# A change to a kernel

A Trainium2 kernel in raw Bass. Each change is traced through the code before it is run; then its result is given, and at the end why.

## The inputs

From the reference program:

~~~python
kernel_name = 'mk_macaron_d1_jaxref_r8_fdc081'
_drawn_inputs = setup_inputs
def setup_inputs(seed: int=0):
    np.random.seed(seed)
    _w = jnp.asarray
    def _L0_attn_setup():
        import jax, jax.numpy as jnp
        import numpy as np
        EMBED_DIM = 128
        NUM_HEADS = 16
        HEAD_DIM = EMBED_DIM // NUM_HEADS
        MASKED = True
        key = jax.random.key(seed)
        ks = jax.random.split(key, 9)
        B, S, E = (4, 256, EMBED_DIM)
        sc = 1.0 / np.sqrt(E)
        return {'x': jax.random.normal(ks[0], (B, S, E), jnp.float32), 'wq': jax.random.normal(ks[1], (E, E), jnp.float32) * sc, 'bq': jax.random.normal(ks[2], (E,), jnp.float32) * 0.02, 'wk': jax.random.normal(ks[3], (E, E), jnp.float32) * sc, 'bk': jax.random.normal(ks[4], (E,), jnp.float32) * 0.02, 'wv': jax.random.normal(ks[5], (E, E), jnp.float32) * sc, 'bv': jax.random.normal(ks[6], (E,), jnp.float32) * 0.02, 'wo': jax.random.normal(ks[7], (E, E), jnp.float32) * sc, 'bo': jax.random.normal(ks[8], (E,), jnp.float32) * 0.02}
    _L0_attn_in = _L0_attn_setup()
    def _L0_ffn_setup():
        import jax, jax.numpy as jnp
        import numpy as np
        N_EXP = 8
        TOP_K = 2
        CAPACITY_FACTOR = 1.25
        key = jax.random.key(seed)
        ks = jax.random.split(key, 5)
        B, T, D = (4, 128, 128)
        H = 4 * D
        E = N_EXP
        x = jax.random.normal(ks[0], (B, T, D), jnp.float32)
        gate_w = jax.random.normal(ks[1], (D, E), jnp.float32) * 0.02
        c_fc = jax.random.normal(ks[2], (E, D, H), jnp.float32) * 0.02
        fc_bias = jnp.zeros((E, 1, H), jnp.float32)
        c_proj = jax.random.normal(ks[3], (E, H, D), jnp.float32) * 0.02
        proj_bias = jnp.zeros((E, 1, D), jnp.float32)
        return dict(x=x, gate_w=gate_w, c_fc=c_fc, fc_bias=fc_bias, c_proj=c_proj, proj_bias=proj_bias)
    _L0_ffn_in = _L0_ffn_setup()
    _d = {'L0_attn_x': _L0_attn_in['x'], 'L0_attn_wq': _L0_attn_in['wq'], 'L0_attn_bq': _L0_attn_in['bq'], 'L0_attn_wk': _L0_attn_in['wk'], 'L0_attn_bk': _L0_attn_in['bk'], 'L0_attn_wv': _L0_attn_in['wv'], 'L0_attn_bv': _L0_attn_in['bv'], 'L0_attn_wo': _L0_attn_in['wo'], 'L0_attn_bo': _L0_attn_in['bo'], 'L0_ffn_gate_w': _L0_ffn_in['gate_w'], 'L0_ffn_c_fc': _L0_ffn_in['c_fc'], 'L0_ffn_fc_bias': _L0_ffn_in['fc_bias'], 'L0_ffn_c_proj': _L0_ffn_in['c_proj'], 'L0_ffn_proj_bias': _L0_ffn_in['proj_bias']}
    _x0 = _d['L0_attn_x']
    _d['L0_attn_x'] = jax.random.normal(jax.random.fold_in(jax.random.key(seed), 1), (4, 1024, 128), dtype=_x0.dtype)
    del _x0
    return _d
def setup_inputs(seed=0):
    import zlib
    import numpy as np
    out = dict(_drawn_inputs(seed))
    spreads = {'L0_ffn_fc_bias': (0.0, 0.452), 'L0_ffn_proj_bias': (0.0, 0.1)}
    factors = {'L0_attn_bq': 8.0, 'L0_attn_bk': 8.0, 'L0_attn_bo': 2.694}
    for name, (base, spread) in spreads.items():
        noise = np.random.default_rng([zlib.crc32(name.encode()), seed]).standard_normal(out[name].shape)
        drawn = base * np.exp(spread * noise) if base else spread * noise
        out[name] = jnp.asarray(drawn.astype(out[name].dtype))
    for name, factor in factors.items():
        out[name] = (out[name] * factor).astype(out[name].dtype)
    return out
~~~

## The kernel

This version passes the check below. Parts that the changes do not touch are left out, as marked.

~~~python
import concourse.bass as bass
from concourse import mybir
from contextlib import ExitStack
def macaron_block_kernel(nc, x, wq, bq, wk, bk, wv, bv, wo, bo, gate_w, c_fc, fc_bias, c_proj, proj_bias, out):
    f32, bf16, i32 = mybir.dt.float32, mybir.dt.bfloat16, mybir.dt.int32
    ALU, ACT, AX = mybir.AluOpType, mybir.ActivationFunctionType, mybir.AxisListType
    P = 128
    B, S, D = x.shape
    N = B * S
    E, _, F = c_fc.shape
    FB = F // P
    T = S // P
    NT = N // P
    NH, DH = 16, D // 16
    TOPK = 2
    CAP = int(1.25 * N * TOPK / E)
    CT = CAP // P
    EPS = 1e-5
    NEG = -3.0e38
    ROW = D + 4
    C_ID, C_P0, C_P1 = D, D + 1, D + 2
    SKIP = 1.0e6
    HS = 4
    NG = NH // HS
# ... lines 25 to 31 left out
    UNITS = [(1, k) for k in range(T)] + [(0, k) for k in range(T // 2)]
    NU = len(UNITS)
# ... lines 34 to 38 left out
    def unit_queries(u, last=False):
# ... lines 40 to 46 left out
    HB = T // 2
# ... lines 48 to 55 left out
        for _, segs, row, col in full:
            for pair in range(2):
                MUNITS.append((hf, pair, segs, row, col, False))
        for segs, row, col in ends:
            for pair in range(2):
                MUNITS.append((hf, pair, segs, row, col, False))
        for pair in range(2):
# ... lines 63 to 85 left out
    LAG = 2
    PTS = LAG + 2
    U_MA = 8
    def bank_uses(first, final):
        uses = []
        for g in range(NG):
# ... lines 92 to 110 left out
            if g == 2 and not first:
                uses.append("r_rk")
            uses.append(("ctx1", g))
# ... lines 114 to 125 stand in the diff
    k_stack = nc.dram_tensor("k_stack", [B * NH * KS, S], bf16, kind="Internal").ap()
    max_rows = nc.dram_tensor("max_rows", [2 * 3 * HS, HALF], bf16, kind="Internal").ap()
    whole = ExitStack()
    with whole:
# ... lines 130 to 133 left out
        def sem(name):
            return whole.enter_context(nc.semaphore(name))
        sb = maker(whole)
        two_banks = [whole.enter_context(nc.psum_tensor(f"banks{i}", [P, 2, 512], f32)) for i in range(4)]
        bank = [two_banks[i // 2][:, i % 2, :] for i in range(8)]
        ident = sb("ident", [P, P])
        identb = sb("identb", [P, P], bf16)
        before = sb("before", [P, P], bf16)
        onesb = sb("onesb", [P, P], bf16)
        zero = sb("zero", [P, CT * ROW])
# ... lines 144 to 157 left out
        window = sb("window", [P, E], i32)
# ... lines 159 to 165 left out
        bv_r, bo_r = sb("bv_r", [P, P]), sb("bo_r", [P, P])
# ... lines 167 to 195 left out
        scattered = [sem("scattered")]
        rows_free = sem("rows_free")
# ... lines 198 to 203 stand in the diff
        def wait_apart(eng, s, n):
            wait(eng, s, n)
            if not isinstance(n, int):
                eng.sem_inc(passed, 1)
        def pairs(eng, count, body):
            body(0, 0)
            body(0, 1)
            if count > 1:
                with eng.Fori(1, count) as h:
                    body(h, 0)
                    body(h, 1)
# ... lines 215 to 330 left out
        def router_scatter(pool, buf, n):
            k, t = divmod(n, T)
            nc.gpsimd.indirect_dma_start(bucket[:, :], bass.IndirectOffsetOnAxis(ap=row_ix[buf][:, k, t:t + 1], axis=0),
                                         rows[buf][:, t, :], None, bounds_check=E * 4 * CAP - 1,
                                         oob_is_err=False).then_inc(scattered[buf], 16)
        WINDOW_STEPS = 3
        def router_windows(dve, s, at):
# ... lines 338 to 345 left out
            nc.vector.tensor_tensor(is_used[:], slot_of[:, None, :].broadcast_to([P, E, CT]),
                                    total[:, :, None].broadcast_to([P, E, CT]), ALU.is_lt).then_inc(s, 1)
        def row_of(table, e):
# ... lines 349 to 368 stand in the diff
                pw = sbe(f"pw{tag}", [P, CT])
# ... lines 370 to 375 stand in the diff
                def _(sp):
# ... lines 377 to 397 stand in the diff
                        t0, n = CHUNKS[g]
                        if g == 0:
                            pe.wait_ge(rows_ld[q], 16 * use + 16)
# ... lines 401 to 447 left out
                def _(act):
                    def gelus(h, q):
                        e = 2 * h + q
                        for cc, (t0, n) in enumerate(CHUNKS):
# ... lines 452 to 455 left out
                            wait(act, y_full, c - 1)
                            for b in range(FB):
                                act.wait_ge(h_full, FB * c + b + 1)
# ... lines 459 to 464 stand in the diff
                        t0, n = CHUNKS[g]
                        dve.wait_ge(t_full, NC * e + g + 1)
                        if g == 0:
# ... lines 468 to 486 stand in the diff
                        step.end()
                    def weighted(e, q, cc):
# ... lines 489 to 493 left out
                        nc.vector.tensor_tensor(y, y_bank[par][:, 0:n * P].rearrange("p (t d) -> p t d", d=D),
                                                bpj[q][:, None, :].broadcast_to([P, n, D]), ALU.add).then_inc(y_done, 1)
                        dve.wait_ge(y_done, c + 1)
# ... lines 497 to 503 stand in the diff
                            if more:
# ... lines 505 to 511 left out
                    with nc.vector.Fori(1, E // 2 - 1) as h:
                        expert(2 * h, 0, h, True)
# ... lines 514 to 538 stand in the diff
                             "gap_ok", "exp_ok", "rk_full", "place_ok", "a_eq", "a_num", "b_hot", "table_full", "slot_ok",
                             "d_chain"))
        got = [[sem(f"got{i}{g}") for g in range(NC)] for i in range(2)]
# ... lines 542 to 548 left out
        with ExitStack() as part:
# ... lines 550 to 595 left out
# ... lines 596 to 602 stand in the diff
                    sp.dma_start(w_up[q][:], c_fc[e]).then_inc(w1_ld[q], 16)
                    sp.dma_start(w_dn[q][:], c_proj[e].rearrange("(b p) d -> p b d", p=P)).then_inc(w1_ld[q], 16)
                    sp.dma_start(b_dn[q][:], proj_bias[e].broadcast_to([P, D])).then_inc(w1_ld[q], 16)
# ... lines 606 to 688 left out
            def _(dve):
# ... lines 690 to 699 left out
                nc.vector.memset(zero[:], 0.0).then_inc(s_zero, 1)
# ... lines 701 to 707 stand in the diff
# ... lines 708 to 892 left out
                def numbers(c):
                    act.wait_ge(a_eq, c + 1)
                    for t in range(U):
                        i = nc.scalar.activation(a_tok[c][:, t, :, 1, :], a_one[c][:, t, :, :], ACT.Copy,
                                                 scale=float(c * U + t))
                    i.then_inc(a_num, 1)
# ... lines 899 to 917 left out
            def _(pe):
# ... lines 919 to 925 stand in the diff
# ... lines 926 to 1021 left out
                with nc.tensor.Fori(1, E // 2 - 1) as h:
                    expert(2 * h, 0, h, True)
# ... lines 1024 to 1029 stand in the diff
        qa_ld = [sem(f"qa_ld{i}") for i in range(2)]
        qb_ld = [sem(f"qb_ld{i}") for i in range(2)]
        kp_ld = [sem(f"kp_ld{i}") for i in range(NG)]
        max_ld = [[sem(f"max_ld{hf}{i}") for i in range(2)] for hf in range(2)]
        max_st, x1_ld, x2_ld, x2_st, x2_bias, stack_st = (
            sem(n) for n in ("max_st", "x1_ld", "x2_ld", "x2_st", "x2_bias", "stack_st"))
# ... lines 1036 to 1041 stand in the diff
        l_chain = [sem(f"l_chain{i}") for i in range(2)]
        f_chain, f_var, f_rstd, f_norm, q0_st, k0_st, st_full, st_evac = (
            sem(n) for n in ("f_chain", "f_var", "f_rstd", "f_norm", "q0_st", "k0_st", "st_full", "st_evac"))
        y_got = [sem(f"y_got{i}") for i in range(2)]
        y_scaled, y_first, x1_ok, x1_st, y_ix = (sem(n) for n in ("y_scaled", "y_first", "x1_ok", "x1_st", "y_ix"))
        with ExitStack() as part:
# ... lines 1048 to 1054 left out
            o_sb = sba("o_sb", [P, S])
# ... lines 1056 to 1065 stand in the diff
            n_st = sba("n_st", [P, T, 6])
# ... lines 1067 to 1076 left out
            m_rows = [sba(f"m_rows{i}", [MR, P], bf16) for i in range(2)]
# ... lines 1078 to 1083 stand in the diff
                def __init__(self, b, kind):
                    self.b, self.kind = b, kind
                    self.first, self.final = kind == "first", kind == "final"
                    uses = {"first": FIRST_USES, "mid": MID_USES, "final": LAST_USES}[kind]
                    if self.first:
                        base = len(PRO)
                    else:
# ... lines 1091 to 1096 stand in the diff
                    return PRO_BANK[name]
                return c_bank
            def is_last(b, g):
                return b == B - 1 and g == NG - 1
# ... lines 1101 to 1121 left out
            def _(sp):
# ... lines 1123 to 1130 left out
                def step(bt, g):
# ... lines 1132 to 1155 left out
                    if not (bt.final and g >= 2):
# ... lines 1157 to 1159 left out
                        load_q(qa[p], nb, ng, qa_ld[p])
# ... lines 1161 to 1166 stand in the diff
                def move(use, hf, b, g, k):
# ... lines 1168 to 1177 left out
                def store_stacks(b):
                    wait_apart(sp, split_ok, 4 * (b + 1))
                    for stack, tiles, order in ((q_stack, parts[0], Q_PART), (k_stack, parts[1], K_PART)):
                        for c, j in enumerate(order):
                            dst = stack[bass.ds(b * NH * KS, NH * KS), :].rearrange("(h c d) n -> c h d n", h=NH, d=DH)[c]
# ... lines 1183 to 1189 stand in the diff
                sp.dma_start(x1[:], xf[0:S, :].rearrange("(t p) d -> p t d", p=P)).then_inc(x1_ld, 16)
# ... lines 1191 to 1201 left out
                sweep(nc.sync, step)
# ... lines 1203 to 1210 stand in the diff
                    (kind, k), same = slot_before(entry, more)
# ... lines 1212 to 1270 left out
                def bank_free(use):
                    wait(pe, c_evac, use)
# ... lines 1273 to 1278 left out
                def turn(use, src, half, to=c_bank):
                    if to is c_bank:
                        bank_free(use)
                    for t in range(4):
                        i = nc.tensor.transpose(to[:, t * P:(t + 1) * P], src(4 * half + t), ident[:])
                    i.then_inc(c_full, 1)
# ... lines 1285 to 1310 left out
                def out_task(at, name, call):
                    to = bank_of(at, name)
                    if name in ("o_t0", "o_t1"):
                        turn(at[name], lambda t: ctx[:, t, :], int(name[-1]), to)
                    elif name in ("o_p0", "o_p1"):
                        by_token(at[name], ctxT, woT, int(name[-1]), to, at[name])
                    elif name in ("r_t0", "r_t1"):
                        if to is c_bank or name == "r_t0":
                            bank_free(at[name])
                        router_transpose(pe, call, 0, int(name[-1]), to, c_full)
                    elif name == "r_lg":
                        bank_free(at[name])
                        router_logits(pe, to, c_full)
                    else:
                        bank_free(at[name])
                        router_ranks(pe, call, to, c_full)
                def step(bt, g):
# ... lines 1328 to 1332 left out
                    for u in range(NU):
# ... lines 1334 to 1337 left out
                        for pair in range(2):
                            slot_free(("score", 2 * u + pair), n, more, first)
                            score(par, g, n, u, pair)
                            if pair == 1:
                                if u >= LAG:
                                    values(par, n, u - LAG)
                                elif not first:
                                    values(1 - par, n - 1, NU - LAG + u)
# ... lines 1346 to 1351 stand in the diff
                            context(at[("ctx0", g - 1)], n - 1, 0)
# ... lines 1353 to 1366 left out
                        if u == NU - 1 and not is_last(b, g):
# ... lines 1368 to 1379 stand in the diff
                            src = rows_l[:, t, 0:D] if half == 0 else rows[0][:, HB + t, 0:D]
                            i = nc.tensor.transpose(c_bank[:, t * P:(t + 1) * P], src, ident[:])
                    elif name[:4] == "r_lg":
                        pe.wait_ge(c_evac, tail_at[f"r_t{half}"] + 1)
                        for t in ts:
                            i = nc.tensor.matmul(c_bank[:, (t - half * HB) * E:(t - half * HB + 1) * E],
                                                 xT[:, t * P:(t + 1) * P], gate[:], start=True, stop=True)
                    else:
# ... lines 1388 to 1399 stand in the diff
                    pe.wait_ge((part_one, rest_ok, split_ok)[j], 2 * half + which + 1)
# ... lines 1401 to 1433 left out
                        max_rows_of(pro_at[("max1", 0)], 0, 0)
# ... lines 1435 to 1444 stand in the diff
            @block.scalar
            def _(act):
# ... lines 1447 to 1475 left out
                def out_take(at, name):
                    half = int(name[-1])
                    dst = ctxT if name[0] == "o" else xT
                    take(at[name], dst[:, half * 512:half * 512 + 512], bank_of(at, name))
# ... lines 1480 to 1554 left out
                def late_exp(half):
# ... lines 1556 to 1565 stand in the diff
            def _(dve):
                def reduce(n, m, slot):
                    last = n == NG * B - 1
# ... lines 1569 to 1673 left out
                def out_task(at, name, b):
                    call = b
                    if name in ("o_p0", "o_p1"):
                        add_out(at, name, b)
                    elif name == "r_lg":
                        dve.wait_ge(c_full, at[name] + 1)
                        held["step"] = router_top2(dve, bank_of(at, name), call * ROUTER_STEPS + 2, c_evac, at[name] + 1)
                    elif name == "r_rk":
                        dve.wait_ge(c_full, at[name] + 1)
                        router_rank(bank_of(at, name), c_evac, held["step"])
                def step(bt, g):
# ... lines 1685 to 1687 left out
                    for u in range(NU):
# ... lines 1689 to 1723 left out
                        if u == NU - 1 and not is_last(b, g):
# ... lines 1725 to 1730 stand in the diff
# ... lines 1731 to 1776 left out
                def late_rank(half, step):
# ... lines 1778 to 1781 left out
                    tk = taken[:].rearrange("p k e -> p (k e)")
                    dve.wait_ge(c_full, use + 1)
# ... lines 1784 to 1792 stand in the diff
# ... lines 1793 to 1835 left out
                for m in range(NM):
                    reduce(0, m, m % 3)
                    if m == 3:
                        norm_task(pro_at, "v1", 0)
# ... lines 1840 to 1850 stand in the diff
                dve.wait_ge(c_evac, tail_at["r_rk1"] + 1)
                router_windows(dve, win2, 0)
# ... lines 1853 to 1858 stand in the diff
# ... lines 1859 to 1861 left out
                    def step(i):
                        c[0] += 1
                        i.then_inc(p_chain, 1)
                        wait_apart(pool, p_chain, base + c[0])
# ... lines 1866 to 1913 left out
                def bias_x2(b):
                    wait_apart(pool, x2_ld, 16 * (b + 1))
                    nc.gpsimd.tensor_tensor(x2[:], x2[:], bo_r[:, None, :].broadcast_to([P, T, D]), ALU.add).then_inc(x2_bias, 1)
# ... lines 1917 to 1928 left out
                def step(bt, g):
# ... lines 1930 to 1933 left out
                    for u in range(NU):
                        if u == (8 if g == 3 else LAG) and more:
# ... lines 1936 to 1943 stand in the diff
                            bias_x2(b - 1)
                        if g == 0 and not bt.final and u < 2:
# ... lines 1946 to 1956 stand in the diff
# ... lines 1957 to 1965 left out
# ... lines 1966 to 1975 stand in the diff
# ... lines 1976 to 1987 left out
                copy_v(0, 0, 0, pro_at["v1"] + 1)
# ... lines 1989 to 2001 stand in the diff
# ... lines 2002 to 2019 left out
~~~

## The check

Each version is built for the chip and then run in the instruction-level simulator with its race detector on. The run must end, and the outputs must be finite and agree with the reference within bounds. A version can fail by a data race, a semaphore race, a deadlock, NaN or inf, wrong values, a read of memory that it has not written, or a refusal by the build. The simulator fills memory that was never written with NaN and refuses most reads of bytes that still belong to an earlier tile. The race detector takes semaphore waits and drains, with what follows from them, as order. Queue order serves between TensorE's matmuls and transposes, except in the row-tile case below; on another engine it does not order a compute instruction's write after an earlier compute instruction's read, whatever the distance. It also counts as data races, when nothing orders them, two engines on one PSUM bank and 32-partition quadrant, reads included; two matmuls from different row tiles of one tiling mode into one bank and quadrant; and two Pool instructions in which different Q7 cores both read or both write the same 16 partitions, the cores being counted from each operand's start partition. A wait on an engine's compute instruction covers its earlier compute instructions. Most reads of SBUF or PSUM bytes last written under another tensor's name are refused, padding included.

## Change 1, to the kernel above

~~~diff
--- before.py
+++ after.py
@@ -114,12 +114,14 @@
         return uses
     PRO = ["x_t0", "q0", "k0", "v0", "x_t1", "q1", "k1", "v1", ("max1", 0)]
     FIRST_USES, MID_USES, LAST_USES = bank_uses(True, False), bank_uses(False, False), bank_uses(False, True)
-    TAIL = ["r_t0", ("ctx1", NG - 1), "r_lg0", "o_t1", "o_p1", "r_rk0", "r_t1", "r_lg1", "r_rk1"]
+    TAIL = ["r_t0", "r_lg0", ("ctx1", NG - 1), "r_rk0", "o_t1", "o_p1", "r_t1", "r_lg1", "r_rk1"]
     TAIL_AT = len(PRO) + len(FIRST_USES) + (B - 2) * len(MID_USES) + len(LAST_USES)
     xf = x.rearrange("b s d -> (b s) d")
     bucket = nc.dram_tensor("bucket", [E * 4 * CAP, ROW], f32, kind="Internal").ap()
     mid = nc.dram_tensor("mid", [N, D], f32, kind="Internal").ap()
     xn_rows = nc.dram_tensor("xn_rows", [N, D], f32, kind="Internal").ap()
+    y_tab = nc.dram_tensor("y_tab", [TOPK * N, D], f32, kind="Internal").ap()
+    y_last = nc.dram_tensor("y_last", [N, D], f32, kind="Internal").ap()
     y_slots = nc.dram_tensor("y_slots", [E * CAP, D], f32, kind="Internal").ap()
     last = out.rearrange("b s d -> (b s) d")
     q_stack = nc.dram_tensor("q_stack", [B * NH * KS, S], bf16, kind="Internal").ap()
@@ -198,6 +200,7 @@
         r_stat, r_rstd, r_shift, r_rows, r_hot, r_exp, r_idx, r_chain = (
             sem(n) for n in ("r_stat", "r_rstd", "r_shift", "r_rows", "r_hot", "r_exp", "r_idx", "r_chain"))
         passed = sem("passed")
+        quarter_ld = [sem(f"quarter_ld{i}") for i in range(B)]
         def wait(eng, s, n):
             if not (isinstance(n, int) and n <= 0):
                 eng.wait_ge(s, n)
@@ -349,20 +352,36 @@
             return nc.sync.value_load(table[0:1, bass.ds(e, 1)], min_val=0, max_val=(4 * E - 1) * CAP)
         CHUNKS = [(0, 4), (4, 4), (8, CT - 8)]
         NC = len(CHUNKS)
-        EXPERT_STEPS = 7
-        def experts(tag, dest):
-            rows_ld = [sem(f"rows_ld{tag}{i}") for i in range(2)]
-            w_ld = [sem(f"w_ld{tag}{i}") for i in range(2)]
-            t_full, t_evac, h_full, h_done, y_full, y_done, y_ready, added, e_chain = (
-                sem(f"{n}{tag}") for n in ("t_full", "t_evac", "h_full", "h_done", "y_full", "y_done", "y_ready",
-                                           "added", "e_chain"))
+        EXPERT_STEPS = 8
+        def by_rows(table, at, piece):
+            return table[at:at + N, :].rearrange("(p n) d -> p n d", p=P)[:, piece * T:piece * T + T, :]
+        def early_rows(gy):
+            return gy[:].rearrange("p t k d -> p (t k d)")[:, 0:CT * ROW].rearrange("p (t c) -> p t c", c=ROW)
+        def early_up(w):
+            return w[:, 0:F]
+        def early_down(w):
+            return w[:, F:F + FB * D].rearrange("p (b d) -> p b d", d=D)
+        def bucket_rows(at):
+            return bucket[bass.ds(at, CAP), :].rearrange("(t p) c -> p t c", p=P)
+        def expert_weights(sp, e, up, down, b_dn, done):
+            sp.dma_start(up, c_fc.rearrange("e d f -> (e d) f")[bass.ds(e * D, D), :]).then_inc(done, 16)
+            sp.dma_start(down, c_proj.rearrange("e f d -> (e f) d")[bass.ds(e * F, F), :]
+                         .rearrange("(b p) d -> p b d", p=P)).then_inc(done, 16)
+            sp.dma_start(b_dn, proj_bias.rearrange("e o d -> (e o) d")[bass.ds(e, 1), :].broadcast_to([P, D])
+                         ).then_inc(done, 16)
+        def experts(tag, dest, gy, ws, bs, rows_ld, w_ld):
+            t_full, t_evac, h_full, h_done, y_full, y_done, y_ready, e_chain = (
+                sem(f"{n}{tag}") for n in ("t_full", "t_evac", "h_full", "h_done", "y_full", "y_done", "y_ready", "e_chain"))
+            sent = [sem(f"sent{tag}{i}") for i in range(2)]
+            sent_last, acc_ld, sum_tab, sum_acc, sum_all, out_st = (
+                sem(f"{n}{tag}") for n in ("sent_last", "acc_ld", "sum_tab", "sum_acc", "sum_all", "out_st"))
             with ExitStack() as part:
                 sbe = maker(part)
-                xb = [sbe(f"xb{tag}{i}", [P, CT, ROW]) for i in range(2)]
-                wfc = [sbe(f"wfc{tag}{i}", [P, F]) for i in range(2)]
-                wpj = [sbe(f"wpj{tag}{i}", [P, FB, D]) for i in range(2)]
+                xb = [early_rows(gy), sbe(f"xb{tag}1", [P, CT, ROW])]
+                wfc = [early_up(w) for w in ws]
+                wpj = [early_down(w) for w in ws]
                 bfc = [sbe(f"bfc{tag}{i}", [P, FB]) for i in range(2)]
-                bpj = [sbe(f"bpj{tag}{i}", [P, D]) for i in range(2)]
+                bpj = bs
                 xbT = [sbe(f"xbT{tag}{i}", [P, CAP]) for i in range(2)]
                 hT = [sbe(f"hT{tag}{i}", [P, FB, 512]) for i in range(2)]
                 ys = [sbe(f"ys{tag}{i}", [P, CT, D]) for i in range(2)]
@@ -370,6 +389,9 @@
                 pd = sbe(f"pd{tag}", [P, CT])
                 ti = sbe(f"ti{tag}", [P, CT])
                 ids = [sbe(f"ids{tag}{i}", [P, CT], i32) for i in range(2)]
+                acc = [sbe(f"acc{tag}{i}", [P, T, D]) for i in range(B)]
+                tab = [[sbe(f"tab{tag}{k}{i}", [P, T, D]) for i in range(B)] for k in range(TOPK)]
+                tab_l = [sbe(f"tab_l{tag}{i}", [P, T, D]) for i in range(B)]
                 block = part.enter_context(nc.Block())
                 t_bank, y_bank, h_bank = bank[0:2], bank[2:4], bank[4:8]
                 @block.sync
@@ -377,21 +399,29 @@
                     def load_rows(e, q, at):
                         wait_apart(sp, t_full, NC * (e - 1))
                         wait_apart(sp, e_chain, EXPERT_STEPS * (e - 1))
-                        sp.dma_start(xb[q][:], bucket[bass.ds(at, CAP), :].rearrange("(t p) c -> p t c", p=P)
-                                     ).then_inc(rows_ld[q], 16)
+                        sp.dma_start(xb[q][:], bucket_rows(at)).then_inc(rows_ld[q], 16)
                     def load_weights(e, q):
                         wait_apart(sp, y_done, NC * (e - 1))
-                        sp.dma_start(wfc[q][:], c_fc.rearrange("e d f -> (e d) f")[bass.ds(e * D, D), :]
-                                     ).then_inc(w_ld[q], 16)
-                        sp.dma_start(wpj[q][:], c_proj.rearrange("e f d -> (e f) d")[bass.ds(e * F, F), :]
-                                     .rearrange("(b p) d -> p b d", p=P)).then_inc(w_ld[q], 16)
-                        sp.dma_start(bpj[q][:], proj_bias.rearrange("e o d -> (e o) d")[bass.ds(e, 1), :]
-                                     .broadcast_to([P, D])).then_inc(w_ld[q], 16)
+                        expert_weights(sp, e, wfc[q], wpj[q], bpj[q][:], w_ld[q])
                     def load(h, q):
                         e = 2 * h + q
                         load_rows(e, q, row_of(window, e))
                         load_weights(e, q)
-                    pairs(nc.sync, E // 2, load)
+                    load_rows(1, 1, row_of(window, 1))
+                    for i in range(B):
+                        sp.dma_start(acc[i][:], by_rows(mid, 0, i)).then_inc(acc_ld, 16)
+                    with nc.sync.Fori(1, E // 2) as h:
+                        load(h, 0)
+                        load(h, 1)
+                    sp.wait_ge(sent[0], 16 * CT * (E // 2))
+                    sp.wait_ge(sent[1], 16 * CT * (E // 2 - 1))
+                    for i in range(B):
+                        for k in range(TOPK):
+                            sp.dma_start(tab[k][i][:], by_rows(y_tab, k * N, i)).then_inc(quarter_ld[i], 16)
+                    sp.wait_ge(sent_last, 16 * CT)
+                    for i in range(B):
+                        sp.wait_ge(sum_tab, i + 1)
+                        sp.dma_start(tab_l[i][:], by_rows(y_last, 0, i)).then_inc(quarter_ld[i], 16)
                 @block.tensor
                 def _(pe):
                     def transposes(e, q, use, g):
@@ -459,6 +489,10 @@
                                 nc.scalar.activation(hT[par][:, b, 0:n * P], h_bank[b][:, 0:n * P], ACT.Gelu,
                                                      bias=bfc[q][:, b:b + 1]).then_inc(h_done, 1)
                     pairs(nc.scalar, E // 2, gelus)
+                    for i in range(B):
+                        act.wait_ge(sum_all, i + 1)
+                        act.dma_start(by_rows(dest, 0, i), acc[i][:]).then_inc(out_st, 16)
+                    act.wait_ge(out_st, 16 * B)
                 @block.vector
                 def _(dve):
                     def turned(e, q, g):
@@ -468,19 +502,21 @@
                             wait(dve, y_full, NC * (e - 1))
                         nc.vector.tensor_copy(xbT[q][:, t0 * P:(t0 + n) * P],
                                               t_bank[(g + NC * q) % 2][:, 0:n * P]).then_inc(t_evac, 1)
-                    def numbers(e, q, use):
+                    def numbers(e, q, use, last=False):
                         step = Steps(dve, e_chain, e * EXPERT_STEPS, EXPERT_STEPS)
                         wait(dve, h_done, FB * NC * (e - 1))
                         step(nc.vector.tensor_copy(bfc[q][:], bias_up[:, bass.ds(e * FB, FB)]))
                         dve.wait_ge(rows_ld[q], 16 * use + 16)
-                        wait(dve, added, 16 * CT * (e - 1))
+                        wait(dve, sent[q], 16 * CT * use)
                         one, used = is_first[:, bass.ds(e, 1), :], is_used[:, bass.ds(e, 1), :]
                         one = one.rearrange("p o t -> p (o t)")
                         used = used.rearrange("p o t -> p (o t)")
-                        nc.vector.tensor_scalar(ti[:], xb[q][:, :, C_ID], SKIP, None, ALU.subtract)
+                        on = 0.0 if last else float(N)
+                        nc.vector.tensor_scalar(ti[:], xb[q][:, :, C_ID], SKIP - on, None, ALU.subtract)
                         step(nc.vector.tensor_tensor(pd[:], xb[q][:, :, C_P0], xb[q][:, :, C_P1], ALU.subtract))
                         step(nc.vector.tensor_tensor(pd[:], pd[:], one, ALU.mult))
                         step(nc.vector.tensor_tensor(pd[:], pd[:], xb[q][:, :, C_P1], ALU.add))
+                        step(nc.vector.scalar_tensor_tensor(ti[:], one, -on, ti[:], ALU.mult, ALU.add))
                         step(nc.vector.tensor_tensor(ti[:], ti[:], used, ALU.mult))
                         step(nc.vector.scalar_tensor_tensor(pw[:], pd[:], 0.5, used, ALU.mult, ALU.mult))
                         step(nc.vector.tensor_scalar(ids[q][:], ti[:], SKIP, None, ALU.add))
@@ -497,7 +533,7 @@
                         nc.vector.tensor_tensor(y, y, pw[:, t0:t0 + n, None].broadcast_to([P, n, D]),
                                                 ALU.mult).then_inc(y_ready, 1)
                     def expert(e, q, use, more):
-                        numbers(e, q, use)
+                        numbers(e, q, use, not more)
                         dve.wait_ge(w_ld[q], 48 * use + 48)
                         weighted(e, q, 0)
                         for g in range(NC):
@@ -514,25 +550,41 @@
                         expert(2 * h + 1, 1, h, True)
                     expert(E - 2, 0, E // 2 - 1, True)
                     expert(E - 1, 1, E // 2 - 1, False)
+                    for i in range(B):
+                        dve.wait_ge(quarter_ld[i], 16 * (1 + TOPK))
+                        nc.vector.tensor_tensor(tab[0][i][:], tab[0][i][:], tab[1][i][:], ALU.add).then_inc(sum_tab, 1)
+                    dve.wait_ge(acc_ld, 16 * B)
+                    for i in range(B):
+                        dve.wait_ge(sum_tab, i + 1)
+                        nc.vector.tensor_tensor(acc[i][:], acc[i][:], tab[0][i][:], ALU.add).then_inc(sum_acc, 1)
+                    for i in range(B):
+                        dve.wait_ge(quarter_ld[i], 16 * (2 + TOPK))
+                        dve.wait_ge(sum_acc, i + 1)
+                        nc.vector.tensor_tensor(acc[i][:], acc[i][:], tab_l[i][:], ALU.add).then_inc(sum_all, 1)
                 @block.gpsimd
                 def _(pool):
-                    def send(h, q):
-                        e = 2 * h + q
-                        wait_apart(pool, added, e * CT * 16)
+                    def send(e, q, table, rows_of, done):
                         for cc, (t0, n) in enumerate(CHUNKS):
                             wait_apart(pool, y_ready, NC * e + cc + 1)
                             for t in range(t0, t0 + n):
                                 nc.gpsimd.indirect_dma_start(
-                                    dest, bass.IndirectOffsetOnAxis(ap=ids[q][:, t:t + 1], axis=0), ys[q][:, t, :],
-                                    None, bounds_check=N - 1, oob_is_err=False, compute_op=ALU.add).then_inc(added, 16)
-                    pairs(nc.gpsimd, E // 2, send)
-                    wait_apart(pool, added, E * CT * 16)
+                                    table[:, :], bass.IndirectOffsetOnAxis(ap=ids[q][:, t:t + 1], axis=0), ys[q][:, t, :],
+                                    None, bounds_check=rows_of - 1, oob_is_err=False).then_inc(done, 16)
+                    send(0, 0, y_tab, TOPK * N, sent[0])
+                    send(1, 1, y_tab, TOPK * N, sent[1])
+                    with nc.gpsimd.Fori(1, E // 2 - 1) as h:
+                        send(2 * h, 0, y_tab, TOPK * N, sent[0])
+                        send(2 * h + 1, 1, y_tab, TOPK * N, sent[1])
+                    send(E - 2, 0, y_tab, TOPK * N, sent[0])
+                    send(E - 1, 1, y_last, N, sent_last)
+                    pool.wait_ge(sent[0], 16 * CT * (E // 2))
+                    pool.wait_ge(sent[1], 16 * CT * (E // 2 - 1))
+                    pool.wait_ge(sent_last, 16 * CT)
         U = NT // 2
         SLOTS = E * CT
         W = TOPK * E
         s_w, s_gate, s_zero = (sem(n) for n in ("s_w", "s_gate", "s_zero"))
         s_iota, s_const, s_cdve, s_wt = (sem(n) for n in ("s_iota", "s_const", "s_cdve", "s_wt"))
-        x_ld = [sem(f"x_ld{i}") for i in range(B)]
         (x_stat, x_mom, x_pow, x_rstd, xt_full, xt_evac, lg_full, lg_done, hot_ok, gap_ok, exp_ok, rk_full, place_ok,
          a_eq, a_num, b_hot, table_full, slot_ok, d_chain) = (
             sem(n) for n in ("x_stat", "x_mom", "x_pow", "x_rstd", "xt_full", "xt_evac", "lg_full", "lg_done", "hot_ok",
@@ -596,7 +648,7 @@
             def _(sp):
                 for b in range(B):
                     sp.dma_start(xin[b][:], xf[b * S:(b + 1) * S, :].rearrange("(t p) d -> p t d", p=P)
-                                 ).then_inc(x_ld[b], 16)
+                                 ).then_inc(quarter_ld[b], 16)
                 def load_weights(e):
                     q = e % 2
                     wait(sp, dn_done, NC * (e - 1))
@@ -701,7 +753,7 @@
                 dve.wait_ge(s_const, 1)
                 nc.vector.tensor_scalar(centre[:], ident[:], -1.0 / D, None, ALU.add).then_inc(gate_ok, 1)
                 def stats(b):
-                    dve.wait_ge(x_ld[b], 16)
+                    dve.wait_ge(quarter_ld[b], 16)
                     for t in range(T):
                         i = nc.vector.bn_stats(st1[:, b * T + t, :], xin[b][:, t, :])
                     i.then_inc(x_stat, 1)
@@ -919,7 +971,7 @@
                 pe.wait_ge(s_const, 3)
                 pe.wait_ge(s_gate, 16)
                 def turn1(b):
-                    pe.wait_ge(x_ld[b], 16)
+                    pe.wait_ge(quarter_ld[b], 16)
                     wait(pe, xt_evac, 2 * (b - 1))
                     for half in range(2):
                         for t in range(4):
@@ -1024,6 +1076,12 @@
                     expert(2 * h + 1, 1, h, True)
                 expert(E - 2, 0, E // 2 - 1, True)
                 expert(E - 1, 1, E // 2 - 1, False)
+        gy = sb("gy", [P, T, TOPK, D])
+        xn = sb("xn", [P, T, D])
+        xnT = sb("xnT", [P, S])
+        early_b = [sb(f"early_b{i}", [P, D]) for i in range(2)]
+        rows_ld2 = [sem(f"rows_ld2{i}") for i in range(2)]
+        w_ld2 = [sem(f"w_ld2{i}") for i in range(2)]
         m_full, m_done, s_full, e_done, masked, pv_done, o_done, c_full, c_evac, parts_ok, v_copied = (
             sem(n) for n in ("m_full", "m_done", "s_full", "e_done", "masked", "pv_done", "o_done", "c_full", "c_evac",
                              "parts_ok", "v_copied"))
@@ -1036,6 +1094,7 @@
         n_stat, n_rstd, n_done, n_chain, part_one, rest_ok, split_ok, cleared, p_chain, v_ones, ctx_chain, win2 = (
             sem(n) for n in ("n_stat", "n_rstd", "n_done", "n_chain", "part_one", "rest_ok", "split_ok", "cleared",
                              "p_chain", "v_ones", "ctx_chain", "win2"))
+        tab_zero = sem("tab_zero")
         half_ok, r_num, n_pow = (sem(n) for n in ("half_ok", "r_num", "n_pow"))
         l_mom, l_var, l_rstd, l_rows, l_hot, l_exp, l_idx = (
             sem(n) for n in ("l_mom", "l_var", "l_rstd", "l_rows", "l_hot", "l_exp", "l_idx"))
@@ -1056,10 +1115,7 @@
             ctx = sba("ctx", [P, T, D])
             ctxT = sba("ctxT", [P, S])
             x1 = sba("x1", [P, T, D])
-            gy = sba("gy", [P, T, TOPK, D])
             y_here = sba("y_here", [P, T, TOPK], i32)
-            xn = sba("xn", [P, T, D])
-            xnT = sba("xnT", [P, S])
             x2 = sba("x2", [P, T, D])
             parts = [[sba(f"{n}{j}", [P, S], bf16) for j in range(3)] for n in ("qp", "kq")]
             rest = sba("rest", [P, 2, 512])
@@ -1078,6 +1134,7 @@
             recip = sba("recip", [P, T // 2, HS])
             block = part.enter_context(nc.Block())
             ring, o_bank, c_bank = two_banks[0:3], bank[6], bank[7]
+            late_bank = bank[0]
             m_bank = c_bank.bitcast(bf16)
             PRO_BANK = {name: bank[i] for i, name in enumerate(PRO[:8])}
             class Batch:
@@ -1091,6 +1148,7 @@
                         base = len(PRO) + len(FIRST_USES) + (b - 1) * len(MID_USES)
                     self.at = {name: base + i for i, name in enumerate(uses)}
             pro_at = {name: i for i, name in enumerate(PRO)}
+            LAST_NORM = Batch(B - 2, "mid").at["v1"]
             tail_at = {name: TAIL_AT + i for i, name in enumerate(TAIL)}
             def bank_of(at, name):
                 if at is pro_at:
@@ -1161,6 +1219,10 @@
                         load_k(nb, ng)
                     if g == 0 and not bt.final:
                         store_x1(b + 1)
+                    if g == 0:
+                        for table, row in ((y_tab, 0), (y_tab, N), (y_last, 0)):
+                            sp.dma_start(by_rows(table, row, b), zero[:, 0:T * D].rearrange("p (t d) -> p t d", d=D)
+                                         ).then_inc(tab_zero, 16)
                     if more:
                         nb, ng = (b, g + 1) if g < NG - 1 else (b + 1, 0)
                         move(at[("max1", g + 1)], 0 if is_last(nb, ng) else 1, nb, ng, 2 * n + 2)
@@ -1183,7 +1245,7 @@
                             sp.dma_start(dst, tiles[j][:]).then_inc(stack_st, 16)
                 def store_x2(at, b):
                     wait_apart(sp, c_evac, at["o_p1"] + 1)
-                    sp.dma_start(last[bass.ds(b * S, S), :].rearrange("(t p) d -> p t d", p=P), x2[:]).then_inc(x2_st, 16)
+                    sp.dma_start(mid[bass.ds(b * S, S), :].rearrange("(t p) d -> p t d", p=P), x2[:]).then_inc(x2_st, 16)
                 def store_x1(b):
                     wait_apart(sp, x1_ok, 2 * (b + 1))
                     sp.dma_start(mid[bass.ds(b * S, S), :].rearrange("(t p) d -> p t d", p=P), x1[:]).then_inc(x1_st, 16)
@@ -1203,8 +1265,17 @@
                 b = B - 1
                 wait_apart(sp, r_rows, B + b)
                 sp.dma_start(x2[:], mid[b * S:(b + 1) * S, :].rearrange("(t p) d -> p t d", p=P)).then_inc(x2_ld, 16)
+                wait_apart(sp, c_evac, LAST_NORM + 1)
+                ws = ((xnT[:], early_b[0]), (xn[:].rearrange("p t d -> p (t d)"), early_b[1]))
+                for e, (w, b_dn) in enumerate(ws):
+                    expert_weights(sp, e, early_up(w), early_down(w), b_dn[:], w_ld2[e])
                 store_x2(tail_at, b)
+                sp.wait_ge(win2, WINDOW_STEPS)
+                at = row_of(window, 0)
+                sp.wait_ge(scattered[0], 16 * TOPK * T * B)
+                sp.dma_start(early_rows(gy), bucket_rows(at)).then_inc(rows_ld2[0], 16)
                 wait_apart(sp, x2_st, 16 * B)
+                sp.wait_ge(tab_zero, 16 * 3 * B)
             @block.tensor
             def _(pe):
                 def slot_free(entry, n, more, first):
@@ -1346,6 +1417,8 @@
                             if more and m0 + pair < m1:
                                 slot_free(("max", m0 + pair), n, more, first)
                                 maxima(ng, nb, m0 + pair, SLOT["max", m0 + pair])
+                            if is_last(b, g) and (u, pair) == (8, 0):
+                                out_task({"o_p0": at["l_p0"]}, "o_p0", b)
                         if u == 1:
                             max_rows_of(at[("max0", g)], n, 1)
                         if u == 2 and ("ctx0", g - 1) in at:
@@ -1368,12 +1441,13 @@
                             context(at[("ctx1", g)], n, 1)
                         if is_last(b, g) and u == 6:
                             context(at[("ctx0", g)], n, 0)
-                        if is_last(b, g) and 7 <= u <= 8:
-                            out_task({"o_t0": at["l_t0"], "o_p0": at["l_p0"]}, ("o_t0", "o_p0")[u - 7], b)
+                        if is_last(b, g) and u == 7:
+                            out_task({"o_t0": at["l_t0"]}, "o_t0", b)
                 def late_task(name):
                     half = int(name[-1])
                     ts = range(half * HB, half * HB + HB)
-                    bank_free(tail_at[name])
+                    if name[:4] != "r_rk":
+                        bank_free(tail_at[name])
                     if name[:3] == "r_t":
                         pe.wait_ge(l_rows, half + 1)
                         for t in range(HB):
@@ -1388,12 +1462,12 @@
                         pe.wait_ge(l_hot, 2 * half + 1)
                         W2 = TOPK * E
                         h = hot[:, half * HB:half * HB + HB].rearrange("p t k e -> p (t k e)")
-                        nc.tensor.matmul(c_bank[:, 0:HB * W2], before[:], h, start=True, stop=False)
+                        nc.tensor.matmul(late_bank[:, 0:HB * W2], before[:], h, start=True, stop=False)
                         for s in range(1, HB):
-                            nc.tensor.matmul(c_bank[:, s * W2:HB * W2], onesb[:], h[:, 0:(HB - s) * W2], start=False,
+                            nc.tensor.matmul(late_bank[:, s * W2:HB * W2], onesb[:], h[:, 0:(HB - s) * W2], start=False,
                                              stop=s == HB - 1)
                         for t in range(HB):
-                            i = nc.tensor.matmul(c_bank[:, HB * W2:HB * W2 + W2], onesb[:], h[:, t * W2:(t + 1) * W2],
+                            i = nc.tensor.matmul(late_bank[:, HB * W2:HB * W2 + W2], onesb[:], h[:, t * W2:(t + 1) * W2],
                                                  start=t == 0, stop=t == HB - 1)
                     i.then_inc(c_full, 1)
                 def stack_parts(half, which, j):
@@ -1435,10 +1509,14 @@
                 sweep(nc.tensor, step)
                 for u in range(NU - LAG, NU):
                     values((NG * B - 1) % 2, NG * B - 1, u)
-                for name in TAIL:
+                    if u == NU - LAG:
+                        late_task("r_t0")
+                for name in TAIL[1:]:
                     if name == ("ctx1", NG - 1):
                         context(tail_at[name], NG * B - 1, 1)
-                    elif name in ("o_t1", "o_p1"):
+                    elif name == "o_t1":
+                        turn(tail_at[("ctx1", NG - 1)] + 1, lambda t: ctx[:, t, :], 1)
+                    elif name == "o_p1":
                         out_task(tail_at, name, B - 1)
                     else:
                         late_task(name)
@@ -1556,10 +1634,10 @@
                     hs = slice(half * HB, half * HB + HB)
                     act.wait_ge(l_hot, 2 * half + 2)
                     nc.scalar.activation(eg[:, hs], gap[:, hs], ACT.Exp).then_inc(l_exp, 1)
+                out_take(tail_at, "r_t0")
                 take_o(NG * B - 1, 1, 0)
-                out_take(tail_at, "r_t0")
+                late_exp(0)
                 out_take(tail_at, "o_t1")
-                late_exp(0)
                 out_take(tail_at, "r_t1")
                 late_exp(1)
             @block.vector
@@ -1725,6 +1803,10 @@
                             context(at[("ctx1", g)], n, g, 1)
                         if is_last(b, g) and u == 6:
                             context(at[("ctx0", g)], n, g, 0)
+                        if is_last(b, g) and u == 5:
+                            dve.wait_ge(x2_ld, 16 * (b + 1))
+                            nc.vector.tensor_tensor(x2[:], x2[:], bo_r[:, None, :].broadcast_to([P, T, D]),
+                                                    ALU.add).then_inc(x2_bias, 1)
                         if is_last(b, g) and u == 8:
                             add_out({"o_p0": at["l_p0"]}, "o_p0", b)
                             late_moments(0, at["l_p0"])
@@ -1784,9 +1866,9 @@
                     if half == 1:
                         dve.wait_ge(c_evac, tail_at["r_rk0"] + 1)
                     step(nc.vector.tensor_tensor(ranks[:, hs].rearrange("p t k e -> p t (k e)"),
-                                                 c_bank[:, 0:HB * W2].rearrange("p (t w) -> p t w", w=W2),
+                                                 late_bank[:, 0:HB * W2].rearrange("p (t w) -> p t w", w=W2),
                                                  tk[:, None, :].broadcast_to([P, HB, W2]), ALU.add))
-                    nc.vector.tensor_tensor(tk, tk, c_bank[:, HB * W2:HB * W2 + W2], ALU.add).then_inc(c_evac, 1)
+                    nc.vector.tensor_tensor(tk, tk, late_bank[:, HB * W2:HB * W2 + W2], ALU.add).then_inc(c_evac, 1)
                     step(nc.vector.tensor_tensor(ranks[:, hs], ranks[:, hs], hot[:, hs], ALU.mult))
                     step(nc.vector.tensor_reduce(rank[:, hs], ranks[:, hs], AX.X, ALU.add))
                     nc.vector.tensor_scalar(over[:, hs], rank[:, hs], float(CAP), SKIP, ALU.is_ge, ALU.mult)
@@ -1840,11 +1922,11 @@
                 sweep(nc.vector, step)
                 b = B - 1
                 step0, step1 = (Steps(dve, l_chain[i], 0, 99) for i in range(2))
+                late_top2(0, step0)
                 context(tail_at[("ctx1", NG - 1)], NG * B - 1, NG - 1, 1)
-                late_top2(0, step0)
+                late_rank(0, step0)
                 add_out(tail_at, "o_p1", b)
                 late_moments(1, tail_at["o_p1"])
-                late_rank(0, step0)
                 late_norm(1)
                 late_top2(1, step1)
                 late_rank(1, step1)
@@ -1853,6 +1935,9 @@
             @block.gpsimd
             def _(pool):
                 PART_STEPS = 4
+                FIRST_HALF, SECOND_HALF = ([k * T + t for k in range(TOPK) for t in range(T) if t // HB == half]
+                                           for half in range(2))
+                LAST_TURNS = [0, 0, 0, 0, 1, 3, 5, 7, 8, 8, 8, 8, 8]
                 def split_max(n, turn_no, k, used):
                     hf = turn_no if n == NG * B - 1 else 1 - turn_no
                     wait_apart(pool, half_ok, 2 * n + turn_no + 1)
@@ -1936,8 +2021,6 @@
                             copy_v(nb, ng, n + 1, at[("max1", g + 1)])
                         if u in masked_of(is_last(b, g)):
                             mask(n, u)
-                        if is_last(b, g) and u == 4:
-                            bias_x2(b)
                         if is_last(b, g) and u == 10:
                             late_rstd(0)
                         if g == 0 and not bt.first and u == 2:
@@ -1946,11 +2029,11 @@
                             scale(b + 1, u)
                         if g == 0 and not bt.final and 3 <= u <= 4:
                             add_x1(b + 1, u - 3)
-                        if not bt.final and (g, u) == (1, 1):
+                        if b + 2 < B and (g, u) == (1, 1):
                             wait_apart(pool, x1_ok, 2 * (b + 2))
                             nc.gpsimd.tensor_copy(y_here[:], y_row[:, bass.ds((b + 2) * T, T), :]).then_inc(y_ix, 1)
                             wait_apart(pool, y_ix, b + 1)
-                        if not bt.final and g in (1, 2) and 2 <= u <= 5:
+                        if b + 2 < B and g in (1, 2) and 2 <= u <= 5:
                             t = (g - 1) * HB + u - 2
                             fetch(y_here, 0, t, t + 1)
                         if u == 7 and more:
@@ -1966,10 +2049,14 @@
                         if g == 3 and not bt.first:
                             if u == 0:
                                 wait_apart(pool, r_idx, b)
-                            for k in (range(3 * u, 3 * u + 3) if u < 4 else range(u + 8, min(u + 9, TOPK * T))):
+                            if is_last(b, g):
+                                turns = SECOND_HALF[LAST_TURNS[u]:LAST_TURNS[u + 1]]
+                            else:
+                                turns = range(3 * u, 3 * u + 3) if u < 4 else range(u + 8, min(u + 9, TOPK * T))
+                            for k in turns:
                                 router_scatter(pool, 0, k)
                         if g == NG - 1 and not bt.first and u == NU - 1:
-                            wait_apart(pool, scattered[0], b * 16 * TOPK * T)
+                            wait_apart(pool, scattered[0], 16 * TOPK * T * b - (16 * TOPK * HB if bt.final else 0))
                             pool.sem_inc(rows_free, 1)
                         if u == NU - 1 and more:
                             split_max(n + 1, 1, 2 * n + 3, at[("max1", g + 1)] + 1)
@@ -1989,13 +2076,15 @@
                 split_max(0, 0, 0, 0)
                 split_max(0, 1, 1, 0)
                 sweep(nc.gpsimd, step)
+                for k in FIRST_HALF:
+                    router_scatter(pool, 0, k)
                 late_rstd(1)
                 for half in range(2):
                     late_scatter(half)
                 for half in range(2):
-                    wait_apart(pool, y_got[half], 16 * TOPK * HB * (B + 1))
+                    wait_apart(pool, y_got[half], 16 * TOPK * HB * B)
                 wait_apart(pool, scattered[0], B * 16 * TOPK * T)
-        experts(2, last)
+        experts(2, last, gy, (xnT[:], xn[:].rearrange("p t d -> p (t d)")), early_b, rows_ld2, w_ld2)
 _INS = ["L0_attn_x", "L0_attn_wq", "L0_attn_bq", "L0_attn_wk", "L0_attn_bk", "L0_attn_wv", "L0_attn_bv", "L0_attn_wo",
         "L0_attn_bo", "L0_ffn_gate_w", "L0_ffn_c_fc", "L0_ffn_fc_bias", "L0_ffn_c_proj", "L0_ffn_proj_bias"]
 _OUTS = [((4, 1024, 128), "float32")]
~~~

### Trace

1. The hunks in order.
- Tables: `TAIL` reordered; DRAM `y_tab`, `y_last` added; `quarter_ld` replaces `x_ld`.
- `experts`: early buffers `gy`, `xnT`, `xn`, `early_b` hold the first experts' rows and weights; `EXPERT_STEPS` 7 to 8; plain scatters on `sent`, `sent_last` replace accumulating ones; `acc`, `tab`, `tab_l` sum the result.
- First layer: its waits are renamed.
- Attention: `gy`, `xn`, `xnT` move to `sb`; SP zeroes the tables on `tab_zero`; `store_x2` goes to `mid`; `late_bank = bank[0]` takes the late ranks; `r_t0` is early; `o_p0` moves to (8,0); the last bias moves from Pool to DVE.
- Pool: fetches end at `b + 2 < B`; the last batch's scatters are split in halves.

2. Sizes. N=4096, CAP=1280, CT=10, ROW=132, T=8. `early_rows` takes 1320 of the 2048 floats in `gy`. `early_up` and `early_down` take 512+512 of the 1024 floats in `xnT` and `xn`. `zero` has 1320 floats, and the zero stores read 1024. The new sum buffers take 16 tiles of 4 KiB, 64 KiB, offset partly by the removed buffers. The persistent total is partly unseen, so no sum can be formed. All early views keep the tensor names, so the reads match their last writers.

3. Are the scattered indices right? For experts 0 to 6, `ti` starts as id − 1e6 + 4096. Adding `one * -4096` gives id − 1e6 for a first choice and id − 1e6 + 4096 otherwise. Multiplying by `used` and adding SKIP gives id, id+4096, or 1e6. The bounds are 8191 and, for expert 7, 4095, so 1e6 is dropped. All these integers are below 2^24, so fp32 holds them exactly. Expert 7 has `on`=0 and holds a token at most once, so `y_last` needs one row per token. Rows within a table are unique, so the lost wait between accumulates costs nothing. The Trainium skill's DMA page makes repeated indices the danger, and none repeat.

4. Does the step count match 8? The `step` calls are bfc, three on `pd`, two on `ti`, `pw`, `ids`: 1+3+2+1+1=8. The unstepped first write of `ti` precedes the stepped `pd`, whose wait covers it. The count closes.

5. Buffer reuse. Before, expert e waited for `added` of e−1 experts, that is through e−2. Now `wait(dve, sent[q], 16 * CT * use)` with e=2, q=0, use=1 gives 160, expert 0; e=4 gives 320; e=7, q=1, use=3 gives 480, experts 1, 3, 5. That frees `ids[q]` and `ys[q]`. SP's ends are 640 on `sent[0]`, 480 on `sent[1]` and 160 on `sent_last`; the issued sends are 4, 3 and 1 experts of 10 DMAs. They agree.

6. `quarter_ld[i]`: 16 from the x load, 32 from two `tab` loads, 16 from `tab_l`. DVE waits 48, then 64. `tab_l` is issued only after `sum_tab` i+1, which follows 48, so no later DMA can fill an earlier count. `acc_ld` is waited whole at 64. Sums run on DVE with `sum_tab` and `sum_acc` waits, and ACT stores after `sum_all`. The piece mapping (p n) is the same for `mid`, both tables and `dest`.

7. Initialised memory. SP zeroes three pieces per batch, 12 DMAs, and waits 192 on `tab_zero`, before the expert block. `zero` was written in the first part. `mid` gets x1, which is loaded to `x2`, then receives `x2`; `x2_st` is waited at 64.

8. Early loads. Weights overwrite `xnT` and `xn` after `LAST_NORM + 1`, the evacuation of batch 2's v1, which builds batch 3. The printed prologue order has v1 after the other matmuls on the normalised batch. Rows go to `gy` after `win2` reaches 3 and `scattered[0]` reaches 1024 = 4*16*16. Expert 0 and 1 weights give 48 on each `w_ld2`; rows 0 give 16 and block 2 loads rows 1. The loop then starts at h=1. Every `use` count closes.

9. Does an unfinished fetch still write `gy`? Two batches before the sweep plus batches 2 and 3 make B, matching `16 * TOPK * HB * B`, provided `b + 2 < B` is settled per trip. For b=0 and 1 it is true, for b=2 false. `sweep` is left out: with a hardware loop over the middle batches the Python test could not separate b=1 from b=2, and the old count B+1 hints that this was once so. It cannot be decided from the printed lines; the same `b` goes to `by_rows` as a plain slice.

10. The tail on `c_evac`, offsets from `TAIL_AT`: r_t0 0, r_lg0 1, ctx1 2, r_rk0 3, o_t1 4, o_p1 5, r_t1 6, r_lg1 7, r_rk1 8. `o_t1` waits offset 3, meaning ctx1 is evacuated; DVE evacuates r_lg0, ctx1, r_rk0 in that order. Can o_t1's evacuation on ACT meet r_rk0's count? The two increments are unordered, but `o_p1` waits 5, which needs both. `late_rank(1)` waits 4 only after DVE's `add_out` of o_p1, hence after both. ACT takes o_t1 after `late_exp(0)`, which needs only `late_top2(0)`, so no cycle shows.

11. Is `bank[0]` free for r_rk0? PE has issued the last `values`, which need the last exponentials; those reads of the ring precede. The wait on ACT's exponentials covers its earlier compute instructions. No collision of two engines shows.

12. r_t0 before the last `values`: it needs l_p0's evacuation (DVE u=8) and `l_rows`. ACT's take comes after its exponentials, which do not wait for it; `take_o` comes later. `o_p0` at (8,0) needs ACT to have taken o_t0 before waiting on score (8,1). That ACT line is left out, so this stays an unproved risk of a cycle.

13. DVE's bias at u=5 waits `x2_ld` 64; SP's load follows `r_rows` B+3, from batch 2's router, whose ranks belong to g=2. It precedes `add_out` at u=8 on the same queue, and `x2_bias` is still incremented.

14. Scatters. `LAST_TURNS` issues 8 second-half turns between u=3 and u=7, and the wait is 768−128=640 = 512+128, which is exact. `late_norm(1)` rewrites `rows[0]`'s second half only, `rows_l` serving half 0. The 8 first-half turns follow the sweep. Whether `late_rank(0)` writes `row_ix[0]`'s first half before they land is in left-out lines; `rows_free` no longer covers them.

15. Weighing. Counts, indices, table coverage and tail order all close. The riskiest new access is the early row load into `gy`; it closes through `scattered[0]` and `win2`, given the fetch bound of step 9. Unseen lines leave three risks: the kind of `b`, ACT's place for o_t0, and `row_ix`. None is shown to fail, so the forecast is a pass with moderate confidence.

Verdict before the run: it passes the check (chance of passing: 64 in 100).

### Result

The version passed the check.

## Why change 1 passed

A near version failed with a semaphore race:

~~~text
SemaphoreRace: SP (I-11674) increments semaphore 111:quarter_ld0 from 48 to 64 and is not ordered after DVE (I-12891)'s wait for it >= 48, which can be met by SP (I-11665) (incremented it to 32), SP (I-11666) (incremented it to 48) and also by SP (I-11666) (incremented it to 48) and this update: on hardware the wait may pass after either.
~~~

From that version to this one:

~~~diff
--- before.py
+++ after.py
@@ -421,4 +421,5 @@
                     sp.wait_ge(sent_last, 16 * CT)
                     for i in range(B):
+                        sp.wait_ge(sum_tab, i + 1)
                         sp.dma_start(tab_l[i][:], by_rows(y_last, 0, i)).then_inc(quarter_ld[i], 16)
                 @block.tensor
~~~

The near version broke at `quarter_ld[i]`, one semaphore that several DMAs raise. In the expert block it starts at 16 from the x load; the two `tab` loads bring it to 32 and 48, and the `tab_l` load to 64. DVE waits `16 * (1 + TOPK)` = 48 and then adds `tab[0][i]` and `tab[1][i]`.

The wait means "both tables landed" only while no fourth DMA can contribute to the count. `sp.wait_ge(sum_tab, i + 1)` ensures that: `sum_tab` reaches i+1 only when DVE's i-th add has completed, which follows its wait for 48. Only then does SP issue the `tab_l` load.

The near version lacked that line. Its message names SP's increment of `quarter_ld0` "from 48 to 64" as "not ordered after" DVE's wait for 48, which the two `tab` loads could meet, or the second of them together with this update. The `sent_last` wait before the loop orders that load after the scatters, not after DVE's wait or the `tab` loads' increments.

The rule is the message's. The Trainium skill's DMA page supports it for the chip: with two DMAs in flight on one semaphore, a later one's early engine completions can fill the count while earlier data is still missing. The second wait, for 64, has no later increment to confuse it.

The trace in hindsight. The forecast was right. Step 6 decided it: "`tab_l` is issued only after `sum_tab` i+1, which follows 48, so no later DMA can fill an earlier count" is exactly the line the near version lacked. Steps 9, 12 and 14 rested on left-out lines: the kind of `b`, ACT's place for o_t0, and the writes of `row_ix`. The pass settles that, in the simulator, no deadlock or reported race arises there and the final `y_got` counts are met. Step 15 named the early row load into `gy` as riskiest; the run that failed points to `quarter_ld` instead.

To carry over. When one semaphore counts several DMAs and a wait uses an intermediate total, check that the DMA taking the count past that total is issued only after something that follows the wait, as `sum_tab` does here, or after the increments that the wait counts.
